# A change to a kernel

A Trainium2 kernel in raw Bass. Each change is traced through the code before it is run; then its result is given, and at the end why.

## The inputs

From the reference program:

~~~python
kernel_name = 'mk_decoder_preln_d2_seqx_r4_00baa5'
~~~

The reference program's inputs, by name, type and shape:

~~~text
x: float32 [2, 1024, 256]
ctx_768: float32 [2, 154, 192]
L0_attn_w_q: float32 [16, 16]
L0_attn_b_q: float32 [16, 16]
L0_attn_phi_q: float32 [16, 16]
L0_attn_w_k: float32 [16, 16]
L0_attn_b_k: float32 [16, 16]
L0_attn_phi_k: float32 [16, 16]
L0_attn_w_v: float32 [16, 16]
L0_attn_b_v: float32 [16, 16]
L0_attn_w_out: float32 [256]
L0_attn_b_out: float32 [256]
L0_xattn_ln1_g: float32 [256]
L0_xattn_ln1_b: float32 [256]
L0_xattn_ln2_g: float32 [192]
L0_xattn_ln2_b: float32 [192]
L0_xattn_Wq: float32 [256, 256]
L0_xattn_bq: float32 [256]
L0_xattn_Wk: float32 [192, 256]
L0_xattn_bk: float32 [256]
L0_xattn_Wv: float32 [192, 256]
L0_xattn_bv: float32 [256]
L0_xattn_Wo: float32 [256, 256]
L0_xattn_bo: float32 [256]
L0_ffn_gate_weight: float32 [8, 256]
L0_ffn_e_score_correction_bias: float32 [8]
L0_ffn_gate_proj: float32 [8, 128, 256]
L0_ffn_up_proj: float32 [8, 128, 256]
L0_ffn_down_proj: float32 [8, 256, 128]
L1_attn_q_w: float32 [256, 256]
L1_attn_q_b: float32 [256]
L1_attn_k_w: float32 [256, 256]
L1_attn_k_b: float32 [256]
L1_attn_v_w: float32 [256, 512]
L1_attn_v_b: float32 [512]
L1_attn_g_w: float32 [256, 512]
L1_attn_g_b: float32 [512]
L1_attn_o_w: float32 [512, 256]
L1_attn_o_b: float32 [256]
L1_xattn_Wq: float32 [256, 512]
L1_xattn_Wk: float32 [192, 512]
L1_xattn_Wv: float32 [192, 512]
L1_xattn_Wo: float32 [512, 256]
L1_xattn_bo: float32 [256]
L1_ffn_k0: bool [512, 1024]
L1_ffn_k1: bool [1024, 1024]
L1_ffn_k2: bool [1024, 256]
L1_ffn_s0: float32 []
L1_ffn_s1: float32 []
L1_ffn_s2: float32 []
~~~

## The kernel

This version passes the check below. Parts that the changes do not touch are left out, as marked.

~~~python
from contextlib import ExitStack
import itertools
import math
import numpy as np
import concourse.bass as bass
from concourse import mybir
from concourse.alu_op_type import AluOpType as ALU
ACT = mybir.ActivationFunctionType
F32 = mybir.dt.float32
F16 = mybir.dt.float16
BF16 = mybir.dt.bfloat16
U8 = mybir.dt.uint8
U32 = mybir.dt.uint32
AX_X = mybir.AxisListType.X
P = 128
B, S, D = 2, 1024, 256
NT = B * S // P
# ... lines 18 to 43 left out
        self.eng, self.sem, self.base, self.seen = eng, sem, 0, 0
# ... lines 45 to 51 left out
        self.before = self.base + self.seen
# ... lines 53 to 56 left out
def wait(eng, sem, n):
    if not (isinstance(n, int) and n <= 0):
        eng.wait_ge(sem, n)
QUADS, SLOTS, EXPS = 8, 9, 12
RING = 24
ROOT2 = math.sqrt(2.0)
QUADS, SLOTS, EXPS = 8, 9, 12
RING = 24
ROOT2 = math.sqrt(2.0)
QUADS, SLOTS, EXPS = 8, 9, 12
RING = 24
ROOT2 = math.sqrt(2.0)
PER_RADIAN = TABLE / (2 * math.pi)
QUADS, SLOTS, EXPS = 8, 9, 12
RING = 24
ROOT2 = math.sqrt(2.0)
PER_RADIAN = TABLE / (2 * math.pi)
QUADS, SLOTS, EXPS = 8, 9, 12
RING = 24
ROOT2 = math.sqrt(2.0)
PER_RADIAN = TABLE / (2 * math.pi)
def table_attention(nc, x, ins, early):
    with ExitStack() as ctx:
        sb = lambda n, s, d=F32: ctx.enter_context(nc.sbuf_tensor(f"t_{n}", s, d))
        signals = ctx.enter_context(Signals(nc))
        sem = lambda n: signals.new(f"t_{n}")
        ps = lambda n, s, d=F32: ctx.enter_context(nc.psum_tensor(f"t_{n}", s, d))
        ident = sb("ident", [P, P])
# ... lines 85 to 93 left out
        pT = sb("pT", [P, RING, 512])
# ... lines 95 to 129 left out
        GROUPS = QUADS // 2
# ... lines 131 to 217 left out
        def _(v):
# ... lines 219 to 226 left out
            def variances(b):
# ... lines 228 to 230 left out
                s0, s1, s2, s3 = (sm[:, k, tiles] for k in range(4))
# ... lines 232 to 235 left out
                v.scalar_tensor_tensor(s3, s1, 1.0 / D, s0, ALU.mult, ALU.add).then_inc(var_ready, 1)
# ... lines 237 to 243 left out
            def normalise(t0, t1, done):
                for t in range(t0, t1):
                    v.tensor_scalar(xn[:, t], x[:, t, :], sm[:, 2, t:t + 1], sm[:, 4, t:t + 1],
                                    ALU.subtract, ALU.mult).then_inc(done, 1)
# ... lines 248 to 328 left out
            def copy_o(g, j):
                v.wait_ge(weighed, SLOTS * g + LAST_SLOT[j] + 1)
# ... lines 331 to 346 left out
            def pre_o(n):
                t0, tiles, c0, wide = place_of(n)
# ... lines 349 to 356 left out
            def post_o(n):
                t0, tiles, c0, wide = place_of(n)
# ... lines 359 to 455 left out
        def _(a):
# ... lines 457 to 493 left out
            def copy_o(g, j):
                a.wait_ge(weighed, SLOTS * g + LAST_SLOT[j] + 1)
                if g:
                    a.wait_ge(ot_turned, 2 * (g - 1) + j + 1)
                a.copy(oT[:, j, :], ot[j][:]).then_inc(ot_copied, 1)
# ... lines 499 to 507 left out
            for h in range(2):
# ... lines 509 to 514 left out
                for c, (w, parts) in enumerate(((cosines, cos_parts), (sines, sin_parts))):
                    a.wait_ge(formed, 2 * h + 1 + c)
                    a.copy(parts[:, :, 0, 512 * h:512 * h + 512], piece(w)).then_inc(rounded, 1)
# ... lines 518 to 634 left out
CTX, CK = 154, 192
# ... lines 636 to 639 left out
class Rows:
    RING = 4
    def __init__(self, nc, ctx, signals, name, x, room):
        sb = lambda n, s, d=F32: ctx.enter_context(nc.sbuf_tensor(f"{name}_{n}", s, d))
        sem = lambda n: signals.new(f"{name}_{n}")
# ... lines 645 to 696 left out
    def high(self, a, n):
        if n % 2 == 0:
            a.wait_ge(self.nm_ready, n // 2 + 1)
        for t in (2 * n, 2 * n + 1):
            wait(a, self.turned, t - self.RING + 1)
            a.activation(self.xh[:, t % self.RING, 0, :], self.x[:, t, :], ACT.Identity, bias=self.sm[:, 0, t:t + 1], scale=self.sm[:, 3, t:t + 1]).then_inc(self.xh_ready, 1)
    def low(self, v, own, n):
# ... lines 704 to 706 left out
        for t in (2 * n, 2 * n + 1):
            v.wait_ge(own.sem, own.base + own.seen - 1 + t % 2)
            v.wait_ge(self.xh_ready, t + 1)
            wait(v, self.turned, t - self.RING + 1)
            v.tensor_tensor(self.xh[:, t % self.RING, 1, :], self.xn[:, t % 2, :], self.xh[:, t % self.RING, 0, :], ALU.subtract).then_inc(self.xn_ready, 1)
# ... lines 712 to 717 left out
    def copy(self, a, t, d):
        a.wait_ge(self.turned, t + 1)
        a.copy(self.tile(t), d.rearrange("p (c k) -> p c k", c=4)).then_inc(self.xT_ready, 1)
QSCALE = (512 // 8) ** -0.5 / WGAIN
class Opening:
    SPANS, FIRST = ((0, 4), (4, 10), (10, NT)), 2
    def __init__(self, signals, x, room):
        sem = lambda n: signals.new(f"op_{n}")
# ... lines 726 to 729 left out
        self.ident = room[:, 1280:1280 + P]
        self.qT = room[:, 1408:2432].rearrange("p (t c k) -> p t c k", t=2, c=4)
# ... lines 732 to 762 left out
    def normalise(self, a, t):
        a.wait_ge(self.nm_ready, 1 + sum(t >= n for n, _ in self.SPANS[1:]))
        wait(a, self.x_turned, t - 1)
        a.activation(self.xn[:, t % 2, :], self.x[:, t, :], ACT.Identity, bias=self.sm[:, 0, t:t + 1], scale=self.sm[:, 3, t:t + 1]).then_inc(self.normed, 1)
# ... lines 767 to 774 left out
    def high(self, a, t, ps):
        a.wait_ge(self.x_turned, t + 1)
        a.copy(self.xT[:, t % 2, 0:2, :], ps[:, 0:D].rearrange("p (c k) -> p c k", c=2)).then_inc(self.x_high, 1)
# ... lines 778 to 780 left out
    def project(self, t_, t, keys, psq):
        if t >= self.FIRST:
            t_.wait_ge(self.q_copied, t)
        t_.wait_ge(self.x_split, t + 1)
        for ec in range(4):
            for c in range(2):
                for px, pw in ((0, 0), (0, 1), (1, 0)):
                    last = t_.matmul(psq[:, P * ec:P * ec + P], keys.wq16[:, pw, c, P * ec:P * ec + P], self.xT[:, t % 2, 2 * px + c, :],
                                     start=(ec + c + px + pw == 0), stop=(c + px == 2), skip_group_check=True)
        last.then_inc(self.q_ready, 1)
    def copy_q(self, a, t, psq):
        a.wait_ge(self.q_ready, t + 1)
        a.mul(self.qT[:, t % 2].rearrange("p c k -> p (c k)"), psq[:], QSCALE).then_inc(self.q_copied, 1)
class Early:
    def __init__(self, nc, ctx, signals):
        sb = lambda n, s, d=F32: ctx.enter_context(nc.sbuf_tensor(f"ce_{n}", s, d))
# ... lines 797 to 822 left out
class Keys:
    NH, SLOTS = 8, 10
# ... lines 825 to 829 left out
        sb = lambda n, s, d=F32: ctx.enter_context(nc.sbuf_tensor(f"ck_{n}", s, d))
        sem = lambda n: signals.new(f"ck_{n}")
        self.kT = sb("kT", [P, 4, B * CTX])
# ... lines 833 to 852 left out
        self.ident = ahead.ident
        self.cT, self.ps = cT, psum
# ... lines 855 to 902 left out
        ps = self.ps[:, i % 2, :]
# ... lines 904 to 920 left out
    def step_high(self, a, i):
        kind, c = self.STEPS[i]
        a.wait_ge(self.prod, i + 1)
        if kind == "k":
            a.mul(self.kT[:, c, :], self.ps[:, i % 2, 0:B * CTX], 1.0 / WGAIN).then_inc(self.k_used, 1)
# ... lines 926 to 934 left out
    def step_product(self, t_, i):
        mm = t_.matmul
        kind, c = self.STEPS[i]
        ps = self.ps[:, i % 2, :]
# ... lines 939 to 971 left out
def single_attention(nc, x, ins, lent, keys, ahead, early, routes):
    SCALE = E1 ** -0.5
    PAIRS, RINGS = NT // 2, 4
    SPANS = ((0, 4), (4, 10), (10, NT))
    CHUNKS = ((0, P), (P, P), (2 * P, B * CTX - 2 * P))
    LO = Keys.LO_ROW
    THREE = ((0, 0), (0, 1), (1, 0))
    with ExitStack() as ctx:
        sb = lambda n, s, d=F32: ctx.enter_context(nc.sbuf_tensor(f"c0_{n}", s, d))
        signals = ctx.enter_context(Signals(nc))
        sem = lambda n: signals.new(f"c0_{n}")
        ps = lambda n, s, d=F32: ctx.enter_context(nc.psum_tensor(f"c0_{n}", s, d))
# ... lines 984 to 998 left out
        mx, rec = sb("mx", [P, 2, 2]), sb("rec", [P, 2, 2, 2])
        pn = sb("pn", [P, 2, 2, 2, P])
        pT = sb("pT", [P, 2, 2, 4, P], F16)
# ... lines 1002 to 1004 left out
        psx, pss, pst, pso, extra = ps("psx", [P, 512]), ps("pss", [P, 2, 512]), ps("pst", [P, 512]), ps("pso", [P, 512]), ps("extra", [P, 512])
        keys.borrow(ahead, early.cT, ps("keys", [P, 2, 512]))
        ident = keys.ident
# ... lines 1008 to 1018 left out
        scored, max_ready, exp_done, rec_ready, p_turned, p_high, p_split = (
            sem(n) for n in ("scored", "max_ready", "exp_done", "rec_ready", "p_turned", "p_high", "p_split"))
        out_ready, x_done = sem("out_ready"), sem("x_done")
# ... lines 1022 to 1032 left out
        def inside(p):
            return 0 <= p < PAIRS
        def two(a):
            return a.rearrange("p (b k) -> p b k", b=B)
        def tokens(k):
            c0, n = CHUNKS[k]
# ... lines 1039 to 1056 left out
        def _(g):
# ... lines 1058 to 1073 left out
            g.memset(pn[:, :, :, 1, :], 0.0).then_inc(made, 1)
# ... lines 1075 to 1087 left out
        def _(v):
# ... lines 1089 to 1129 left out
            def x_low(p):
                if inside(p):
                    v.wait_ge(x_high, p + 1)
                    v.tensor_tensor(xT[:, p % RINGS, 2:4, :], psx[:].rearrange("p (c k) -> p c k", c=2), xT[:, p % RINGS, 0:2, :], ALU.subtract).then_inc(x_split, 1)
            def maxima(p):
                if inside(p):
                    v.wait_ge(scored, p + 1)
                    wait(v, exp_done, p - 1)
                    v.tensor_reduce(mx[:, p % 2, :], two(pss[:, p % 2, 0:2 * CTX]), AX_X, ALU.max, negate=True).then_inc(max_ready, 1)
            def shares(p):
                if inside(p):
                    q = p % 2
                    v.wait_ge(exp_done, p + 1)
# ... lines 1143 to 1145 left out
            def p_low(p):
                if inside(p):
                    q = p % 2
                    v.wait_ge(p_high, p + 1)
                    v.tensor_tensor(pT[:, q, 1].rearrange("p s k -> p (s k)"), pst[:], pT[:, q, 0].rearrange("p s k -> p (s k)"), ALU.subtract).then_inc(p_split, 1)
            def add(p):
                if inside(p):
                    v.wait_ge(out_ready, p + 1)
                    v.wait_ge(rec_ready, p + 1)
                    for i in range(2):
                        t = 2 * p + i
                        last = v.scalar_tensor_tensor(x[:, t, :], pso[:, D * i:D * i + D], rec[:, p % 2, 1, i:i + 1], x[:, t, :], ALU.mult, ALU.add)
                    last.then_inc(x_done, 1)
            def woven(s):
                if s in WEIGH_OUT:
                    vo_low(WEIGH_OUT.index(s))
# ... lines 1162 to 1189 left out
            x_low(0)
# ... lines 1191 to 1204 left out
            v.scalar_tensor_tensor(row[r], extra[r, 0:B * CTX], SCALE, row_high[r], ALU.mult, ALU.subtract).then_inc(row_ready, 1)
            offsets(1)
            x_low(1)
            keys.low_of(v, 2)
            keys.low_of(v, 3)
            for s in STEPS:
# ... lines 1211 to 1213 left out
                p_low(s - 1)
                maxima(s + 1)
                if s >= 0:
                    x_low(s + 2)
# ... lines 1218 to 1243 left out
        def _(a):
# ... lines 1245 to 1247 left out
            def normalise(p):
                if inside(p):
                    a.wait_ge(nm_ready, 1 + sum(2 * p >= t0 for t0, _ in SPANS[1:]))
                    wait(a, x_turned, p - 1)
                    for t in (2 * p, 2 * p + 1):
                        a.activation(xn[:, t % 4, :], x[:, t, :], ACT.Identity, bias=sm[:, 0, t:t + 1], scale=sm[:, 3, t:t + 1]).then_inc(normed, 1)
            def high_x(p):
                if inside(p):
                    a.wait_ge(x_turned, p + 1)
                    wait(a, scored, p - RINGS + 1)
                    a.copy(xT[:, p % RINGS, 0:2, :], psx[:].rearrange("p (c k) -> p c k", c=2)).then_inc(x_high, 1)
# ... lines 1259 to 1264 left out
            def exps(p):
                if inside(p):
                    q = p % 2
                    a.wait_ge(max_ready, p + 1)
                    a.wait_ge(made, 6)
                    wait(a, p_turned, p - 1)
                    wait(a, rec_ready, p - 1)
                    for i in range(2):
                        flat = pn[:, q, i].rearrange("p s k -> p (s k)")
                        last = a.activation(flat[:, 0:CTX], pss[:, q, CTX * i:CTX * i + CTX], ACT.Exp, bias=mx[:, q, i:i + 1], scale=1.0, accum_out=flat[:, CTX:CTX + 1])
                    last.then_inc(exp_done, 1)
            def high_p(p):
                if inside(p):
                    a.wait_ge(p_turned, p + 1)
                    wait(a, out_ready, p - 1)
                    a.copy(pT[:, p % 2, 0].rearrange("p s k -> p (s k)"), pst[:]).then_inc(p_high, 1)
            def woven(s):
                if s in WEIGH_OUT:
                    b = WEIGH_OUT.index(s)
# ... lines 1284 to 1290 left out
            normalise(0)
# ... lines 1292 to 1296 left out
            normalise(1)
# ... lines 1298 to 1305 left out
            a.copy(c16[:, 0, 0, :], full[:, 0, :]).then_inc(c_high, 1)
# ... lines 1307 to 1319 left out
            a.mul(row_high[r], extra[r, 0:B * CTX], SCALE).then_inc(row_hi, 1)
            a.mul(row[0:1], extra[0:1, 0:B * CTX], SCALE).then_inc(row_hi, 1)
            high_x(1)
            normalise(2)
# ... lines 1324 to 1326 left out
            for s in STEPS:
                woven(s)
                exps(s + 1)
# ... lines 1330 to 1332 left out
                high_p(s)
                high_x(s + 3)
                normalise(s + 4)
# ... lines 1336 to 1346 left out
                if s in (7, 8):
                    for t in (2 * s - 14, 2 * s - 13):
                        routes.copy(a, t, TURNED[t % 2])
# ... lines 1350 to 1352 left out
        def _(t_):
            mm = t_.matmul
            def parted(d, pairs):
                todo = [(l[:, pl], r[:, pr]) for l, r in pairs for pl, pr in THREE]
                for n, (l, r) in enumerate(todo):
                    last = mm(d, l, r, start=(n == 0), stop=(n == len(todo) - 1))
                return last
            def turn_x(p):
                if inside(p):
                    t_.wait_ge(normed, 2 * p + 2)
                    wait(t_, x_split, p)
                    for c in range(2):
                        for i in range(2):
                            last = t_.transpose(psx[:, 2 * P * c + P * i:2 * P * c + P * i + P], xn[:, (2 * p + i) % 4, P * c:P * c + P], ident[:])
                    last.then_inc(x_turned, 1)
            def project(n):
                w = wk16 if n < 2 else wv16
                c = n % 2
                if n == 0:
                    t_.wait_ge(c_split, 2)
                    t_.wait_ge(in_split, 4)
                    t_.wait_ge(c_mid, 1)
                    t_.wait_ge(c_ends, 2)
                if n >= 2:
                    t_.wait_ge(in_split, 4)
                    t_.wait_ge(a_split, n - 1)
                parted(KV_BANK[n], [(w[0:r, :, ch, P * c:P * c + P], c16[0:r, :, ch, :]) for ch, r in ((0, P), (1, CK - P))]).then_inc(kv_made, 1)
            def score(p):
                if inside(p):
                    b, q, r = p // (PAIRS // B), p % 2, p % RINGS
                    t_.wait_ge(x_split, p + 1)
                    wait(t_, exp_done, p - 1)
                    for i in range(2):
                        d = pss[:, q, CTX * i:CTX * i + CTX]
                        for c in range(2):
                            for px, pw in THREE:
                                mm(d, xT[:, r, 2 * px + c, P * i:P * i + P], A[:, pw, c, b, :], start=(i + c + px + pw == 0), stop=False, skip_group_check=True)
                        last = mm(d, one16[:], row[:, CTX * b:CTX * b + CTX], start=False, stop=True, skip_group_check=True)
                    last.then_inc(scored, 1)
            def turn_p(p):
                if inside(p):
                    t_.wait_ge(exp_done, p + 1)
                    wait(t_, p_split, p)
                    if p == 0:
                        t_.wait_ge(kv_split, 3)
                    for k in range(4):
                        last = t_.transpose(pst[:, P * k:P * k + P], pn[:, p % 2, k // 2, k % 2, :], ident[:])
                    last.then_inc(p_turned, 1)
            def output(p):
                if inside(p):
                    b, q = p // (PAIRS // B), p % 2
                    t_.wait_ge(p_split, p + 1)
                    wait(t_, x_done, p)
                    if p % (PAIRS // B) == 0:
                        t_.wait_ge(vo_split, b + 1)
                    for i in range(2):
                        for k in range(2):
                            for pa, pw in THREE:
                                last = mm(pso[:, D * i:D * i + D], pT[:, q, pa, 2 * i + k, :], VO[:, pw, b, k, :],
                                          start=(i + k + pa + pw == 0), stop=(k + pa == 2), skip_group_check=True)
                    last.then_inc(out_ready, 1)
            def woven(s):
                if s in WEIGH_OUT:
                    weigh_out(WEIGH_OUT.index(s))
                for i in WOVEN.get(s, ()):
                    keys.step_product(t_, i)
            def weigh_out(b):
# ... lines 1420 to 1428 left out
                for n, (ec, (pv, pw)) in enumerate((ec, pp) for ec in range(2) for pp in THREE):
                    mm(d[:, 0:D], v16[:, pv, ec, CTX * b:CTX * b + P], wo16[:, pw, ec, :], start=(n == 0), stop=(n == 5), skip_group_check=True)
                mm(d[:, D:2 * D], keys.pick, bo16[:], start=False, stop=False, skip_group_check=True)
                for n, (ec, (pv, pw)) in enumerate((ec, pp) for ec in range(2) for pp in THREE):
                    last = mm(d[0:REST, D:2 * D], v16[:, pv, ec, CTX * b + P:CTX * b + CTX], wo16[:, pw, ec, :], start=False, stop=(n == 5), skip_group_check=True)
# ... lines 1434 to 1436 left out
            for k, (c0, n) in enumerate(CHUNKS):
                d, _ = tokens(k)
                t_.transpose(d[:, 0:P], early.cT[:, 0, c0:c0 + n], ident[:])
                last = t_.transpose(d[:, P:CK], early.cT[0:CK - P, 1, c0:c0 + n], ident[0:CK - P, 0:CK - P])
# ... lines 1441 to 1445 left out
            for c, r in ((0, P), (1, CK - P)):
                for k, (c0, n) in enumerate(CHUNKS):
                    last = t_.transpose(back(c)[:, c0:c0 + n], cn[0:n, k, P * c:P * c + r], ident[0:n, 0:n])
# ... lines 1449 to 1452 left out
            for ec in range(2):
                for dc in range(2):
                    last = mm(extra[:, 500 + ec:501 + ec], wq[:, dc, P * ec:P * ec + P], early.gain[:, dc, 1:2], start=(ec + dc == 0), stop=(dc == 1), skip_group_check=True)
            last.then_inc(qb_made, 1)
            project(0)
            project(1)
# ... lines 1459 to 1461 left out
            for c in range(2):
                parted(A_BANK[c], [(wqT16[:, :, ec, P * c:P * c + P], k16[:, :, ec, :]) for ec in range(2)]).then_inc(a_made, 1)
            t_.wait_ge(qb_ready, 1)
            for ec in range(2):
                last = mm(extra[0:LO + 1, 0:B * CTX], qb[:, ec, :], kfull[:, ec, :], start=(ec == 0), stop=(ec == 1))
# ... lines 1467 to 1470 left out
            for s in STEPS:
                score(s + 1)
                output(s - 2)
                if s == -1:
                    project(2)
                    project(3)
                woven(s)
                turn_p(s)
                turn_x(s + 3)
                if s == 7:
                    t_.wait_ge(lent.made, 5)
                    t_.wait_ge(vo_split, 2)
                    t_.wait_ge(x_split, PAIRS)
                if s in (7, 8):
                    for t in (2 * s - 14, 2 * s - 13):
                        routes.turn(t_, t, TURNED[t % 2], lent.id16, t - 1)
                if s == 9:
                    routes.logit(t_, 0, psl)
def headed_attention(nc, x, ins, keys, signs, rows, opening):
    NH, SLOTS = Keys.NH, Keys.SLOTS
# ... lines 1491 to 1497 stand in the diff
        sem = lambda n: signals.new(f"c1_{n}")
        ps = lambda n, s, d=F32: ctx.enter_context(nc.psum_tensor(f"c1_{n}", s, d))
        x_split = opening.x_split
# ... lines 1501 to 1514 stand in the diff
        STEPS = range(-1, NT + 4)
        def inside(t):
# ... lines 1517 to 1526 stand in the diff
            def weigh_rest(t):
# ... lines 1528 to 1534 stand in the diff
            own.link(g.memset(pn[:, :, NH, Keys.ONE_AT:Keys.ONE_AT + 1], 1.0))
            signs.identity(g, own)
            for s in STEPS:
                weigh_rest(s - 1)
                if s == 2:
                    opening.power(g, 2)
                signs.on_gpsimd(g, own, s)
                if s == 1:
                    rows.constants(g)
                if s in (10, 14):
                    rows.power(g, (s - 10) // 4)
        @block.vector
        def _(v):
            own = Tally(v, s_v)
            L = own.link
            def x_low(t):
                if inside(t) and t >= opening.FIRST:
                    opening.low(v, t, psx)
            def maxima(t, j):
                if inside(t):
                    if j == 0:
                        wait(v, exp_done, 3 * (t - 1))
                        v.wait_ge(two_scored, t + 1)
                    else:
# ... lines 1559 to 1565 stand in the diff
                    v.wait_ge(exp_done, 3 * (t + 1))
# ... lines 1567 to 1594 stand in the diff
                if s == 2:
                    opening.statistics(v, own, 2)
                    opening.spread(v, own, 2)
                if s == 4:
                    opening.offsets(v, 2)
                if s in (7, 8):
                    v.wait_ge(x_done, 2 * s - 12)
                    rows.statistics(v, own, 2 * s - 14, 2 * s - 12)
                if s == 9:
                    rows.spread(v, own, 0)
                if s == 11:
                    rows.offsets(v, 0)
                if s in (12, 13):
                    rows.low(v, own, s - 12)
# ... lines 1609 to 1618 left out
        def _(a):
            def normalise(t):
                if inside(t) and t >= opening.FIRST + 2:
                    opening.normalise(a, t)
            def high_x(t):
                if inside(t) and t >= opening.FIRST:
                    a.wait_ge(q_ready, t - 1)
                    opening.high(a, t, psx)
            def copy_q(t):
                if inside(t) and t >= opening.FIRST:
                    wait(a, scored, 2 * (t - 1))
                    wait(a, two_scored, t - 1)
                    opening.copy_q(a, t, psq)
            def exps(t, j):
                if inside(t):
                    q, k = t % 2, FIRST[j]
                    a.wait_ge(max_ready, 3 * t + j + 1)
                    if j == 0:
# ... lines 1637 to 1663 stand in the diff
                if s in (16, 17):
                    rows.high(a, s - 14)
                for t in TURN_AT.get(s, ()):
                    rows.copy(a, t, ROW_BANKS[t % 2])
        @block.tensor
        def _(t_):
            mm = t_.matmul
            three = ((0, 0), (0, 1), (1, 0))
            def turn_x(t):
                if inside(t) and t >= opening.FIRST:
                    opening.turn(t_, t, psx)
            def project(t):
                if inside(t) and t >= opening.FIRST:
                    opening.project(t_, t, keys, psq)
            def score(t):
                if inside(t):
# ... lines 1680 to 1726 stand in the diff
                    if t % 2:
                        t_.wait_ge(q_copied, NT)
                    rows.turn(t_, t, ROW_BANKS[t % 2], signs.id16, t - 1)
NE = 8
WSCALE = 64.0
NBLK, BT = 4, 512
class Lent:
    def __init__(self, nc, ctx, signals):
        sb = lambda n, s, d=F32: ctx.enter_context(nc.sbuf_tensor(f"gw_{n}", s, d))
        self.raw = sb("raw", [P, 3, 2048])
        self.parts = [sb(n, [P, 2, 2048], F16) for n in ("gate", "up", "down")]
        self.landed = [signals.new(f"gw_landed{j}") for j in range(3)]
        self.high_done, self.low_done = signals.new("gw_high_done"), signals.new("gw_low_done")
        self.id16 = sb("id16", [P, P], F16)
        self.limit, self.after = sb("limit", [P, NE]), sb("after", [P, NE, NE])
# ... lines 1742 to 1777 left out
class Routes(Rows):
    def __init__(self, nc, ctx, signals, x, room):
        super().__init__(nc, ctx, signals, "mr", x, room)
        sb = lambda n, s, d=F32: ctx.enter_context(nc.sbuf_tensor(f"mr_{n}", s, d))
        sem = lambda n: signals.new(f"mr_{n}")
# ... lines 1783 to 1785 left out
        self.s, self.sc = sb("s", [P, NT, NE]), sb("sc", [P, TPB, NE])
        self.grp, self.cnt4, self.cnt8, self.den = sb("grp", [P, TPB, 4]), sb("cnt4", [P, TPB, 4]), sb("cnt8", [P, TPB, NE]), sb("den", [P, TPB])
        self.gt, self.below = sb("gt", [P, TPB, NE, NE]), sb("below", [P, TPB, NE])
        self.cw16 = sb("cw16", [P, NT, 2, NE], F16)
# ... lines 1790 to 1807 left out
    def copy_weights(self, a, b, psw, lent):
        a.wait_ge(self.cw_turned, b + 1)
        a.copy(lent.cwT[0:2 * NE, BT * b:BT * b + BT], psw).then_inc(self.cwT_ready, 1)
# ... lines 1811 to 1826 left out
    def among(self, v, own, vals, n, top, lent):
# ... lines 1828 to 1833 left out
        own.mark(v.tensor_reduce(top, above, AX_X, ALU.add))
        L(v.tensor_reduce(below, above.rearrange("p t i j -> p t j i"), AX_X, ALU.add))
# ... lines 1836 to 1847 left out
    def choice(self, v, own, b, lent):
# ... lines 1849 to 1852 left out
        L(v.tensor_reduce(den[:], s, AX_X, ALU.add))
# ... lines 1854 to 1858 left out
def experts(nc, x, ins, lent, ahead, routes):
    with ExitStack() as ctx:
        sb = lambda n, s, d=F32: ctx.enter_context(nc.sbuf_tensor(f"m_{n}", s, d))
        signals = ctx.enter_context(Signals(nc))
        sem = lambda n: signals.new(f"m_{n}")
        ps = lambda n, s, d=F32: ctx.enter_context(nc.psum_tensor(f"m_{n}", s, d))
# ... lines 1865 to 1877 left out
        psx = shared.bitcast(F16)[:, 512:1024]
# ... lines 1879 to 1902 left out
        def _(v):
# ... lines 1904 to 1918 left out
            def add(b):
                v.wait_ge(down, (b + 1) * NE)
                for j in range(4):
                    ins_ = v.scalar_tensor_tensor(x[:, 4 * b + j, :], acc[:, j, :], 1.0 / WSCALE, x[:, 4 * b + j, :], ALU.mult, ALU.add)
                ins_.then_inc(added, 1)
# ... lines 1924 to 1928 left out
            for n in range(NBLK * NE):
# ... lines 1930 to 1935 left out
                if b + 1 < NBLK:
# ... lines 1937 to 1940 left out
                    if e in TILES_AT:
                        routes.low(v, own, 2 * (b + 1) + TILES_AT.index(e))
# ... lines 1943 to 1950 left out
        def _(a):
# ... lines 1952 to 1958 left out
            def high(n):
# ... lines 1960 to 1962 left out
                a.copy(hp[:, n % 3, 0, :], h[:, n % 2, :]).then_inc(hi_done, 1)
            gate(0)
            routes.copy_weights(a, 0, psw, lent)
            for n in range(1, NBLK * NE):
# ... lines 1967 to 1969 left out
                if b + 1 < NBLK:
                    t = TPB * (b + 1)
                    if e == TILES_AT[0]:
                        routes.high(a, 2 * b + 2)
                        routes.copy(a, t, psx)
                    if e == TILES_AT[1]:
                        routes.high(a, 2 * b + 3)
                        routes.copy(a, t + 1, psx)
                        routes.copy(a, t + 2, psx)
                    if e == LOGITS_AT:
                        routes.copy(a, t + 3, psx)
# ... lines 1981 to 1986 left out
        def _(t_):
            mm = t_.matmul
            t_.wait_ge(lent.made, 5)
            def gate_up(n):
                b, e, k = n // NE, n % NE, n % 2
                for w, d, s in ((gw, psg[:, k, :], g_ready), (uw, psu[:, k, :], u_ready)):
                    if n >= 2:
                        t_.wait_ge(silu_done if w is gw else h_ready, n - 1)
                    for c in range(2):
                        for px, pw in ((0, 0), (0, 1), (1, 0)):
                            last = mm(d, w[:, pw, 1024 * c + P * e:1024 * c + P * e + P], routes.block(b)[:, 2 * px + c, :],
# ... lines 1998 to 2006 left out
                mm(psc[:, 0, :], pick[:, e, :], cwT[:, BT * b:BT * b + BT], start=True, stop=True).then_inc(u_ready, 1)
            def project(n):
                b, e, k = n // NE, n % NE, n % 3
                t_.wait_ge(parts_done, n + 1)
                if n == 0:
                    t_.wait_ge(lent.low_done, 6)
                if e == 0 and b:
                    t_.wait_ge(added, b)
                for j in range(4):
                    for ph_, pw in ((0, 0), (0, 1), (1, 0)):
                        last = mm(acc[:, j, :], hp[:, k, ph_, P * j:P * j + P], dw[:, pw, D * e:D * e + D],
                                  start=(e == 0 and j % 2 == 0 and ph_ + pw == 0), stop=(e == NE - 1 and ph_ == 1), skip_group_check=True)
                last.then_inc(down, 1)
# ... lines 2020 to 2022 left out
            for n in range(2, NBLK * NE + 2):
# ... lines 2024 to 2027 left out
                if b + 1 < NBLK:
                    if e == TILES_AT[1]:
                        routes.turn(t_, t + 1, psx, id16, t + 1)
                    if e == LOGITS_AT:
                        routes.turn(t_, t + 3, psx, id16, t + 3)
                project(n - 2)
                if b + 1 < NBLK:
                    if e in TILES_AT:
                        routes.turn(t_, t + 2 * TILES_AT.index(e), psx, id16, t + 2 * TILES_AT.index(e))
# ... lines 2037 to 2040 left out
                if (b, e) == (NBLK - 1, 0):
                    t_.wait_ge(routes.xT_ready, NT)
# ... lines 2043 to 2045 left out
VC = VD + 1
# ... lines 2047 to 2068 left out
class Ahead:
    SPANS = ((0, 4), (4, 12), (12, NT))
# ... lines 2071 to 2073 left out
        sb = lambda n, s, d=F32: ctx.enter_context(nc.sbuf_tensor(f"ra_{n}", s, d))
        sem = lambda n: signals.new(f"ra_{n}")
# ... lines 2076 to 2079 left out
        self.ident = sb("ident", [P, P])
# ... lines 2081 to 2100 left out
        self.last = room[:, 4096:4096 + 1536]
# ... lines 2102 to 2172 left out
    def high(self, a, t, ps):
        a.wait_ge(self.turned, t + 1)
        a.copy(self.xT[:, 0:2, P * t:P * t + P], ps[:, 0:2 * P].rearrange("p (c k) -> p c k", c=2)).then_inc(self.high_done, 1)
# ... lines 2176 to 2189 left out
    def high_two(self, a, t, ps):
        a.wait_ge(self.turned, t + 2)
        a.copy(self.two(0, t), ps.rearrange("p (i c k) -> p i c k", i=2, c=2)).then_inc(self.high_done, 2)
# ... lines 2193 to 2215 left out
    def rotated_high_first(self, a, ps):
        parts, heads = self.parts_first(ps)
        a.wait_ge(self.rot_done, 1)
        a.copy(parts[:, :, :, 0:KD], heads).then_inc(self.rot_high, 1)
# ... lines 2220 to 2312 left out
def retention(nc, x, ins, ahead, opening, keys):
    with ExitStack() as ctx:
        sb = lambda n, s, d=F32: ctx.enter_context(nc.sbuf_tensor(f"r_{n}", s, d))
        signals = ctx.enter_context(Signals(nc))
        sem = lambda n: signals.new(f"r_{n}")
        ps = lambda n, s, d=F32: ctx.enter_context(nc.psum_tensor(f"r_{n}", s, d))
        psq, psv = ps("psq", [P, 512]), ps("psv", [P, 512])
        ptr = ps("ptr", [P, 512])
        pss = ps("pss", [P, 2, 512])
        pso = ps("pso", [P, 2, 512])
# ... lines 2323 to 2350 left out
        def inside(t):
            return 0 <= t < NT
        def turned_parts(t):
            return rot[:, t % ROTS] if t else ahead.rot0
        def upto(eng, s, n):
            if n > 0:
                eng.wait_ge(s, min(n, NT))
        STEPS = range(-2, NT + 3)
        FIRST = 4
# ... lines 2360 to 2417 left out
        def _(v):
# ... lines 2419 to 2433 left out
            def x_low(t):
                if inside(t) and t >= FIRST:
                    ahead.low(v, t, psq)
# ... lines 2437 to 2449 left out
            def centre(t):
                if inside(t):
# ... lines 2452 to 2457 left out
                    v.tensor_reduce(sm[:, q, 1, :], sq[:], AX_X, ALU.add).then_inc(sq_used, 1)
            def rotate(t):
                if inside(t) and t:
# ... lines 2461 to 2471 left out
                    v.tensor_tensor(psq[:], psq[:], rb[:], ALU.add).then_inc(rot_done, 1)
# ... lines 2473 to 2490 left out
            def add(t):
                if inside(t):
                    v.wait_ge(o_ready, t + 1)
                    v.scalar_tensor_tensor(x[:, t, :], psd[:, 256:512], 1.0 / GAIN, x[:, t, :], ALU.mult, ALU.add).then_inc(x_added, 1)
# ... lines 2495 to 2524 left out
        def _(a):
            def squares(t):
                if inside(t):
# ... lines 2528 to 2531 left out
                    a.copy(cen[:, q].rearrange("p (a h) d -> p a h d", a=2), heads[:, :, :, 0:VD]).then_inc(cen_done, 1)
                    wait(a, sq_used, t)
                    a.activation(sq[:].rearrange("p (a h) d -> p a h d", a=2), heads, ACT.Square, scale=VD ** -0.5).then_inc(sq_done, 1)
            def high(t, j):
                if inside(t):
# ... lines 2537 to 2539 left out
                    a.copy(att[:, t % 2, 0, 2 * j:2 * j + 2].rearrange("p h g m -> p (h g m)"), pss[:].rearrange("p j m -> p (j m)")).then_inc(hi_done, 1)
            def copy_turned(t, n, turned, done):
                if inside(t):
# ... lines 2543 to 2546 left out
                    a.copy(qkT[:, t % 2, which].rearrange("p a g m -> p (a g m)"), ptr16[:, 0:wide]).then_inc(done, 1)
            def rotated_high(t):
                if inside(t) and t:
# ... lines 2550 to 2552 left out
                    a.copy(turned_parts(t)[:, 0:2, :, 0:KD], psq[:].rearrange("p (a h d) -> p a h d", a=2, h=HR)).then_inc(rot_high, 1)
# ... lines 2554 to 2569 left out
            def z_high(t):
                if inside(t):
                    a.wait_ge(z_turned, t + 1)
                    wait(a, o_ready, t - 1)
                    a.copy(zT[:, t % 2, 0].rearrange("p c m -> p (c m)"), ptr[:]).then_inc(zhi_done, 1)
# ... lines 2575 to 2610 left out
        def _(t_):
            mm = t_.matmul
            t_.wait_ge(ahead.made, 3)
            def score(t, half):
                if inside(t):
                    q = t % 2
                    if half == 0:
                        t_.wait_ge(k_copied, t + 1)
                        wait(t_, lo_done, 2 * t)
                    else:
                        t_.wait_ge(lo_done, 2 * t + 1)
                    for g in range(4):
                        for j in range(2):
                            h = 2 * half + j
                            r = slice(32 * h, 32 * h + 32)
                            mm(pss[:, j, P * g:P * g + P], qkT[r, q, 1, g, :], qkT[r, q, 0, g, :], start=(g == 0), stop=False, skip_group_check=True)
                        for j in range(2):
                            h = 2 * half + j
                            r = slice(32 * h, 32 * h + 32)
                            last = mm(pss[:, j, P * g:P * g + P], qkT[r, q, 2, g, :], qkT[r, q, 0, g, :], start=False, stop=True, skip_group_check=True)
                    last.then_inc(scored, 1)
            def weigh(t):
                if inside(t):
# ... lines 2634 to 2640 left out
                    for g in range(4):
                        bank, c0 = g // 2, 4 * VC * (g % 2)
# ... lines 2643 to 2651 left out
            def project(t, d, c0, done):
                todo = [(xT[:, 2 * px + c, P * t:P * t + P], w16[:, pw, c, c0:c0 + 512]) for c in range(2) for px, pw in ((0, 0), (0, 1), (1, 0))]
                for i, (l, r) in enumerate(todo):
                    last = mm(d, l, r, start=(i == 0), stop=(i == len(todo) - 1))
                last.then_inc(done, 1)
# ... lines 2657 to 2671 left out
            def output(t):
                if inside(t):
                    q = t % 2
                    if t == 0:
                        t_.wait_ge(ahead.o_split, 1)
                        t_.wait_ge(ahead.b_ready, 1)
                    t_.wait_ge(z_split, t + 1)
                    wait(t_, x_added, t)
                    upto(t_, kept_state, t + 3)
                    todo = [(zT[:, q, pz, c, :], wo16[:, pw, c, :]) for c in range(4) for pz, pw in ((0, 0), (0, 1), (1, 0))]
                    todo += [(one16[:], b16[:, 0:D])]
                    for i, (l, r) in enumerate(todo):
                        last = mm(psd[:, 256:512], l, r, start=(i == 0), stop=(i == len(todo) - 1), skip_group_check=True)
                    last.then_inc(o_ready, 1)
# ... lines 2686 to 2725 left out
            for s in STEPS:
# ... lines 2727 to 2742 left out
                if s == NT:
                    t_.wait_ge(rot_low, NT)
                    t_.wait_ge(lo_done, 2 * NT)
# ... lines 2746 to 2753 left out
        sb = lambda n, s, d=F32: ctx.enter_context(nc.sbuf_tensor(f"fs_{n}", s, d))
        sem = lambda n: signals.new(f"fs_{n}")
# ... lines 2756 to 2815 left out
def signed_ffn(nc, x, ins, out, signs, rows, keys, room):
    with ExitStack() as ctx:
        sb = lambda n, s, d=F32: ctx.enter_context(nc.sbuf_tensor(f"f_{n}", s, d))
        signals = ctx.enter_context(Signals(nc))
        sem = lambda n: signals.new(f"f_{n}")
        ps = lambda n, s, d=F32: ctx.enter_context(nc.psum_tensor(f"f_{n}", s, d))
# ... lines 2822 to 2840 left out
        acc, psx = ps("acc", [P, 2, D]), ps("psx", [P, 2, 512], F16)
# ... lines 2842 to 2850 left out
        CHUNKS = (0, 4, 1, 5, 2, 6, 3, 7)
# ... lines 2852 to 2857 left out
        def raw_parts(b, i):
            n, bank = CHUNKS[i], tile_bank(b, i)
# ... lines 2860 to 2900 left out
        def _(v):
# ... lines 2902 to 2940 left out
            def add(b, j, bank):
                for t in (TPB * b + j, TPB * b + j + 1):
                    v.wait_ge(summed, TPB * b + j + 2)
                    v.scalar_tensor_tensor(x[:, t, :], bank[:, t % 2, :], signs.sign[:, 5:6], x[:, t, :], ALU.mult, ALU.add).then_inc(added, 1)
# ... lines 2945 to 3005 left out
        def _(a):
# ... lines 3007 to 3015 left out
            def token_high(b, i, j):
# ... lines 3017 to 3022 left out
                a.copy(tm[:, b % 2, 0, i, j], hf[i][j]).then_inc(t_high, 1)
# ... lines 3024 to 3027 left out
            def keep(u, done, into, freed, kept):
                a.wait_ge(done, u + 1)
                wait(a, freed, u - 1)
                a.copy(into[u % 2], halves(z[u % 2])).then_inc(kept, 1)
# ... lines 3032 to 3099 left out
        def _(t_):
            mm = t_.matmul
            def tile(b, i):
                n, bank = CHUNKS[i], tile_bank(b, i)
# ... lines 3104 to 3168 left out
            def sums(b, j, bank):
                if j % 2 == 0:
                    wait(t_, added, TPB * b + (j if bank is acc else 0))
# ... lines 3172 to 3261 left out
def laid_out(a):
    flat = lambda n, *axes: np.ascontiguousarray(a[n].transpose(*axes))
# ... lines 3264 to 3291 left out
~~~

## The check

Each version is built for the chip and then run in the instruction-level simulator with its race detector on. The run must end, and the outputs must be finite and agree with the reference within bounds. A version can fail by a data race, a semaphore race, a deadlock, NaN or inf, wrong values, a read of memory that it has not written, or a refusal by the build. The simulator fills memory that was never written with NaN and refuses most reads of bytes that still belong to an earlier tile.

## Change 1, to the kernel above

~~~diff
--- before.py
+++ after.py
@@ -1491,7 +1491,8 @@
     BANKS = ((0, 2, 4), (1, 3, 5), (6, 7))
     ORDER = (6, 1, 0, 3, 2, 7, 4, 5)
     FIRST = (2, 0, 1)
-    GROUPS = ((1, 4, 8), (0, 0, 4), (0, 8, 10))
+    RING, LAST = 5, NT - 1
+    GROUPS = ((3, 4, 8), (4, 0, 4), (0, 8, 10))
     with ExitStack() as ctx:
         sb = lambda n, s, d=F32: ctx.enter_context(nc.sbuf_tensor(f"c1_{n}", s, d))
         signals = ctx.enter_context(Signals(nc))
@@ -1501,14 +1502,15 @@
         qT, q_ready, q_copied = opening.qT, opening.q_ready, opening.q_copied
         mx, tot = sb("mx", [P, 2, 9]), sb("tot", [P, 2, 2, NH])
         pt, pn = sb("pt", [P, 2, NH, CTX]), sb("pn", [P, 2, SLOTS, P])
-        pT = sb("pT", [P, 2, 2, SLOTS, P], F16)
+        ph, pT = sb("ph", [P, 2, 2, SLOTS, P], F16), sb("pT", [P, 2, 2, SLOTS, P], F16)
         ident = opening.ident
-        psx, psq, pss, pst, pso = ps("psx", [P, 512]), ps("psq", [P, 512]), ps("pss", [P, 3, 512]), ps("pst", [P, 2, 512]), ps("pso", [P, 512])
+        psx, psq, pss, pso = ps("psx", [P, 512]), ps("psq", [P, 512]), ps("pss", [P, RING, 512]), ps("pso", [P, 512])
         s_v, s_g = sem("s_v"), sem("s_g")
         max_ready, exp_done = sem("max_ready"), sem("exp_done")
         six_scored, two_scored, scored = sem("six_scored"), sem("two_scored"), sem("scored")
         total_ready, main_weighed, rest_weighed, p_turned, p_high, p_split = (
             sem(n) for n in ("total_ready", "main_weighed", "rest_weighed", "p_turned", "p_high", "p_split"))
+        parted_high, parted, p_landed = sem("parted_high"), sem("parted"), [sem(f"p_landed{q}") for q in range(2)]
         out_ready, x_done = sem("out_ready"), sem("x_done")
         TURN_AT = {NT - 2: (0,), NT - 1: (1, 2), NT: (3,)}
         ROW_BANKS = (psx.bitcast(F16)[:, 512:1024], psq.bitcast(F16)[:, 0:512])
@@ -1517,10 +1519,16 @@
             return 0 <= t < NT
         def flat(a):
             return a.rearrange("p s k -> p (s k)")
+        def bank(t, k):
+            return (3 * t + FIRST.index(k)) % RING
         block = ctx.enter_context(nc.Block())
         @block.sync
         def _(sp):
             signs.load(sp, ins)
+            for t in range(LAST):
+                sp.wait_ge(parted, t + 1)
+                wait(sp, out_ready, t - 1)
+                sp.dma_start(pT[:, t % 2].rearrange("p a s k -> p (a s) k"), ph[:, t % 2].rearrange("p a s k -> p (a s k)"), transpose=True).then_inc(p_landed[t % 2], 16)
         @block.gpsimd
         def _(g):
             own = Tally(g, s_g)
@@ -1528,7 +1536,7 @@
                 if inside(t):
                     q = t % 2
                     g.wait_ge(total_ready, t + 1)
-                    wait(g, p_turned, 3 * (t - 1))
+                    wait(g, parted, t - 1)
                     rest = pn[:, q, NH:SLOTS, :].rearrange("p g (h k) -> p (g h) k", k=32)[:, :, 0:REST]
                     g.tensor_tensor(rest, pt[:, q, :, P:CTX], tot[:, q, 1, :].unsqueeze(2).broadcast_to((P, NH, REST)), ALU.mult).then_inc(rest_weighed, 1)
             own.link(g.memset(pn[:, :, NH:SLOTS, :], 0.0))
@@ -1559,7 +1567,7 @@
                         v.wait_ge(scored, 2 * t + 2)
                     k = FIRST[j]
                     n = len(BANKS[k])
-                    v.tensor_reduce(mx[:, t % 2, 3 * k:3 * k + n], pss[:, k, 0:n * CTX].rearrange("p (h k) -> p h k", k=CTX), AX_X, ALU.max, negate=True).then_inc(max_ready, 1)
+                    v.tensor_reduce(mx[:, t % 2, 3 * k:3 * k + n], pss[:, bank(t, k), 0:n * CTX].rearrange("p (h k) -> p h k", k=CTX), AX_X, ALU.max, negate=True).then_inc(max_ready, 1)
             def weigh(t):
                 if inside(t):
                     q = t % 2
@@ -1567,28 +1575,32 @@
                     wait(v, rest_weighed, t - 1)
                     v.reciprocal(tot[:, q, 1, :], tot[:, q, 0, :]).then_inc(total_ready, 1)
                     v.wait_ge(total_ready, t + 1)
-                    wait(v, p_turned, 3 * (t - 1))
+                    wait(v, parted, t - 1)
                     v.tensor_tensor(pn[:, q, 0:NH, :], pt[:, q, :, 0:P], tot[:, q, 1, :].unsqueeze(2).broadcast_to((P, NH, P)), ALU.mult).then_inc(main_weighed, 1)
+            def part_low(t):
+                if inside(t) and t < LAST:
+                    q = t % 2
+                    v.wait_ge(parted_high, t + 1)
+                    v.tensor_tensor(flat(ph[:, q, 1]), flat(pn[:, q]), flat(ph[:, q, 0]), ALU.subtract).then_inc(parted, 1)
             def p_low(t, j):
-                if inside(t):
-                    q = t % 2
-                    bank, a, b = GROUPS[j]
-                    v.wait_ge(p_high, 3 * t + j + 1)
-                    v.tensor_tensor(flat(pT[:, q, 1, a:b, :]), pst[:, bank, 0:P * (b - a)], flat(pT[:, q, 0, a:b, :]), ALU.subtract).then_inc(p_split, 1)
+                if t == LAST:
+                    b, s0, s1 = GROUPS[j]
+                    v.wait_ge(p_high, j + 1)
+                    v.tensor_tensor(flat(pT[:, t % 2, 1, s0:s1, :]), pss[:, b, 0:P * (s1 - s0)], flat(pT[:, t % 2, 0, s0:s1, :]), ALU.subtract).then_inc(p_split, 1)
             def add(t):
                 if inside(t):
                     v.wait_ge(out_ready, t + 1)
                     v.scalar_tensor_tensor(x[:, t, :], pso[:, 0:D], 1.0 / XSCALE, x[:, t, :], ALU.mult, ALU.add).then_inc(x_done, 1)
             for s in STEPS:
-                x_low(s + 1)
-                p_low(s - 2, 1)
+                maxima(s, 0)
                 weigh(s - 1)
-                add(s - 3)
-                p_low(s - 2, 2)
-                maxima(s, 0)
+                for j in range(3):
+                    p_low(s - 1, j)
                 maxima(s, 1)
-                p_low(s - 1, 0)
                 maxima(s, 2)
+                x_low(s + 2)
+                part_low(s - 1)
+                add(s - 4)
                 if s == 0:
                     signs.scales(v)
                 signs.on_vector(v, s - 1)
@@ -1637,27 +1649,33 @@
                         wait(a, main_weighed, t - 1)
                         wait(a, rest_weighed, t - 1)
                     for n, h in enumerate(BANKS[k]):
-                        last = a.activation(pt[:, q, h, :], pss[:, k, n * CTX:n * CTX + CTX], ACT.Exp,
+                        last = a.activation(pt[:, q, h, :], pss[:, bank(t, k), n * CTX:n * CTX + CTX], ACT.Exp,
                                             bias=mx[:, q, 3 * k + n:3 * k + n + 1], scale=1.0, accum_out=tot[:, q, 0, h:h + 1])
                     last.then_inc(exp_done, 1)
+            def part_high(t):
+                if inside(t) and t < LAST:
+                    q = t % 2
+                    a.wait_ge(main_weighed, t + 1)
+                    a.wait_ge(rest_weighed, t + 1)
+                    wait(a, p_landed[q], 16 * (t // 2))
+                    a.copy(flat(ph[:, q, 0]), flat(pn[:, q])).then_inc(parted_high, 1)
             def high_p(t, j):
-                if inside(t):
-                    q = t % 2
-                    bank, b0, b1 = GROUPS[j]
-                    a.wait_ge(p_turned, 3 * t + j + 1)
+                if t == LAST:
+                    b, s0, s1 = GROUPS[j]
+                    a.wait_ge(p_turned, j + 1)
                     if j == 0:
                         wait(a, out_ready, t - 1)
-                    a.copy(flat(pT[:, q, 0, b0:b1, :]), pst[:, bank, 0:P * (b1 - b0)]).then_inc(p_high, 1)
+                    a.copy(flat(pT[:, t % 2, 0, s0:s1, :]), pss[:, b, 0:P * (s1 - s0)]).then_inc(p_high, 1)
             for s in STEPS:
+                exps(s, 0)
                 high_x(s + 2)
-                high_p(s - 2, 2)
-                normalise(s + 4)
-                high_p(s - 1, 0)
-                exps(s, 0)
-                high_p(s - 1, 1)
+                part_high(s - 1)
+                for j in range(3):
+                    high_p(s - 1, j)
                 exps(s, 1)
                 exps(s, 2)
-                copy_q(s + 1)
+                normalise(s + 4)
+                copy_q(s + 2)
                 signs.on_scalar(a, s)
                 if s in (11, 12):
                     rows.high(a, s - 11)
@@ -1680,47 +1698,45 @@
                     b, q = t // TB, t % 2
                     t_.wait_ge(q_copied, t + 1)
                     for n, h in enumerate(ORDER):
-                        if n == 0:
-                            wait(t_, exp_done, 3 * t)
+                        k, c0 = next((k, CTX * hs.index(h)) for k, hs in enumerate(BANKS) if h in hs)
+                        if n < 3:
+                            wait(t_, exp_done, 3 * t + FIRST.index(k) - RING + 1)
                         if h == 7:
                             t_.wait_ge(six_scored, t + 1)
-                        k, c0 = next((k, CTX * hs.index(h)) for k, hs in enumerate(BANKS) if h in hs)
                         r = slice(64 * (h % 2), 64 * (h % 2) + 64)
-                        last = mm(pss[:, k, c0:c0 + CTX], qT[r, q, h // 2, :], keys.kT[r, h // 2, CTX * b:CTX * b + CTX],
+                        last = mm(pss[:, bank(t, k), c0:c0 + CTX], qT[r, q, h // 2, :], keys.kT[r, h // 2, CTX * b:CTX * b + CTX],
                                   start=(c0 == 0), stop=True, skip_group_check=True)
                         if h in (4, 5, 6, 7):
                             last.then_inc({6: six_scored, 7: two_scored}.get(h, scored), 1)
             def turn_p(t, j):
-                if inside(t):
-                    bank, a, b = GROUPS[j]
+                if t == LAST:
+                    b, s0, s1 = GROUPS[j]
                     if j == 0:
                         t_.wait_ge(main_weighed, t + 1)
-                        wait(t_, p_split, 3 * (t - 1) + 1 if t else 0)
-                    if j == 1:
-                        wait(t_, p_split, 3 * t)
                     if j == 2:
                         t_.wait_ge(rest_weighed, t + 1)
-                        t_.wait_ge(p_split, 3 * t + 2)
-                    for k in range(a, b):
-                        last = t_.transpose(pst[:, bank, P * (k - a):P * (k - a) + P], pn[:, t % 2, k, :], ident)
+                    for k in range(s0, s1):
+                        last = t_.transpose(pss[:, b, P * (k - s0):P * (k - s0) + P], pn[:, t % 2, k, :], ident)
                     last.then_inc(p_turned, 1)
             def output(t):
                 if inside(t):
                     b, q = t // TB, t % 2
-                    t_.wait_ge(p_split, 3 * (t + 1))
+                    if t < LAST:
+                        t_.wait_ge(p_landed[q], 16 * (t // 2 + 1))
+                    else:
+                        t_.wait_ge(p_split, 3)
                     wait(t_, x_done, t)
                     todo = [(pT[:, q, pa, k, :], keys.VO[:, pw, b, k, :]) for k in range(SLOTS) for pa, pw in three]
                     for n, (l, r) in enumerate(todo):
                         last = mm(pso[:, 0:D], l, r, start=(n == 0), stop=(n == len(todo) - 1))
                     last.then_inc(out_ready, 1)
             for s in STEPS:
-                turn_p(s - 1, 0)
-                turn_p(s - 1, 1)
-                project(s + 1)
-                output(s - 2)
+                score(s + 1)
+                project(s + 2)
                 turn_x(s + 3)
-                turn_p(s - 1, 2)
-                score(s + 1)
+                for j in range(3):
+                    turn_p(s - 1, j)
+                output(s - 3)
                 for t in TURN_AT.get(s, ()):
                     t_.wait_ge(signs.made, 1)
                     t_.wait_ge(x_split, NT)
~~~

### Trace

1. The hunks in order.
   - Constants: `RING, LAST = 5, NT - 1` are added. `GROUPS` gets new banks 3, 4, 0 with the same slot ranges.
   - Allocations: `ph` is added, fp16 `[P, 2, 2, SLOTS, P]`. `pst` goes and `pss` grows to five banks. Semaphores `parted_high`, `parted` and two `p_landed` are added.
   - `bank(t, k)` is added, and the sync engine issues one transposing DMA per tile 0..14, from `ph` to `pT`.
   - GpSimd `weigh_rest`: the wait moves from `p_turned` to `parted`.
   - Vector: `maxima` and `weigh` are edited, `part_low` is new, `p_low` runs for the last tile only, and the loop is reordered with `add(s - 4)`.
   - Scalar: `part_high` is new, `high_p` runs for the last tile only, and the loop is reordered.
   - Tensor: `score` uses ring banks, `turn_p` runs for the last tile only, `output` waits on `p_landed` or `p_split`, and the loop is reordered with `output(s - 3)`.

2. PSUM space. `psx`, `psq` and `pso` take one bank each and `pss` takes five. That makes eight 2 KiB banks, exactly what the Trainium skill's PSUM page gives per partition. `ph` adds 2*2*10*128*2 = 10240 bytes per partition. The SBUF total cannot be formed from the printed lines.

3. Is a ring bank overwritten too early? Group number G = 3t + `FIRST.index(k)` lands in bank G % 5, so its previous user is G - 5. `wait(t_, exp_done, 3 * t + FIRST.index(k) - RING + 1)` demands G - 4 exps, which is exactly group G - 5 finished.
   - Tile 0: all the counts are nonpositive.
   - Tile 2, banks 1, 2, 3: counts 2, 3, 4.
   - Tile 15, banks 0, 1, 2: counts 41, 42, 43.

   The heads with n < 3 are 6, 1 and 0, the first of each bank. They cover k = 2, 1, 0 and carry `start=(c0 == 0)`. Each exp follows its maximum through `max_ready`, so both readers are covered.

4. Heads 6 and 7 share a bank from two row tiles, and `t_.wait_ge(six_scored, t + 1)` still separates them. The other two banks hold only even or only odd heads. No collision appears there.

5. The last tile's transposes use banks 3, 4 and 0. Tile 14 has base 42 % 5 = 2 and used banks 2, 3, 4; tile 15 used 0, 1, 2. `turn_p(15, 0)` waits for `main_weighed` 16, behind `exp_done` 48. All score readers are finished by then.

6. Are the `ph` and `pT` slots reused safely? `part_high(t)` waits for `p_landed[q]` at 16 * (t // 2). For t = 2 that is 16, tile 0's landing; for t = 3 it is 16 on the other semaphore, tile 1's. The DMA of tile t waits for `out_ready` t - 1, so `output(t - 2)` has read `pT`. That output itself waited for the earlier landing, so one semaphore never has two DMAs in flight. `parted` follows `part_low`, which follows `part_high`, so the source is written before the DMA starts.

7. Operands of the transpose: 2-byte data, an SBUF destination, 128 partitions, issued from sync. All fit the DMA page's constraint table. The source is `[128, 2560]` and the destination `[128, 20, 128]`; whether the builder accepts that blocked form is not printed. The sync queue is the only transposing stream visible.

8. `pn` reuse: `weigh(t)` and `weigh_rest(t)` wait for `parted` t - 1, which is `part_low(t - 2)` done. For t = 15 the count is 14, and 15 increments exist. The padding of `pn` is written by `g.memset(pn[:, :, NH:SLOTS, :], 0.0)`, issued before the GpSimd loop.

9. A middle trip, s = 8, for progress.
   - PE: `score(9)` needs `q_copied` 10, from `copy_q(9)` in scalar step 7, and up to `exp_done` 25, from `exps(8, 0)` at the head of scalar step 8.
   - PE: `project(10)` needs `x_split` 11, from `x_low(10)` in vector step 8. That needs `high_x(10)` in scalar step 8, whose `turn_x(10)` ran in PE step 7.
   - PE: `output(5)` needs `x_done` 5, from `add(4)` in vector step 8, which needs `output(4)` of PE step 7.
   - Scalar: `part_high(7)` needs `weigh(7)`, placed after `maxima(8, 0)` and before the rest of the vector step.

   Nothing circles here.

10. First trips. At s = -1, `score(0)` runs and `turn_x(2)` follows. At s = 0, `high_x(2)`, `x_low(2)`, `project(2)` and `copy_q(2)` follow in turn. At s = 1 `score(2)` finds `q_copied` 3. `normalise(4)` at s = 0 needs `x_turned` 3, from `turn_x(2)`. The start closes.

11. The step where the last tile takes its special path, s = 16: does the new lag of `add` fit?
    - Vector queue: `weigh(15)`, then `p_low(15, 0..2)`, and only at the end `add(12)`, from `add(s - 4)`.
    - Scalar queue: `high_p(15, 0)` has `wait(a, out_ready, t - 1)`, that is `out_ready` 14.
    - PE queue: `turn_p(15, 0..2)`, then `output(13)`, from `output(s - 3)`.

    `out_ready` reaches 14 only with `output(13)`, one increment per tile from tile 0. `output(13)` has `wait(t_, x_done, t)`, so `x_done` 13. That count needs `add(0)` to `add(12)`.

12. Could `add(12)` have run earlier? `s - 4 == 12` gives s = 16 alone, and vector step 15 ended with `add(11)`, so `x_done` stands at 12. The vector queue is strict FIFO according to the Trainium skill's PSUM page, and its program stands at the wait `v.wait_ge(p_high, j + 1)` with j = 0. `p_high` has no other source, since `high_p` is gated by `if t == LAST`.

    The cycle is: vector `p_low(15, 0)` waits for `p_high` 1; scalar `high_p(15, 0)` waits for `out_ready` 14; PE `output(13)` waits for `x_done` 13; vector `add(12)` stands behind `p_low(15, 0)`. Every schedule reaches it.

13. Remaining places. Row transposes at s = 14 and 15 need `x_split` 16 (`x_low(15)`, s = 13) and `q_copied` 16 (`copy_q(15)`, s = 13), both available. `rows.statistics` at s = 7 and 8 needs `x_done` 2 and 4; `add(3)` and `add(4)` close those steps' preceding counts at 4 and 5. Lines 1609 to 1618 of the vector loop are left out and cannot be judged. The tail scores and ring reads showed no unordered access before the stop.

14. Weighing: the cycle at s = 16 is certain from the printed lines. A build refusal of the blocked DMA transpose, or lack of SBUF space, would come first but has no printed support. The forecast is a hang in the last-tile step.

Verdict before the run: it deadlocks (chance of passing: 4 in 100).

### Result

The version deadlocked.

~~~text
DeadlockException: Deadlock detected!
simulate(): machine quiescent with 49 timeline(s) still parked — deadlock:
  core 0 I-12731: parked on SemWait { wait: SyncWait { sync_type: semaphore, id: 159, ant_name: Some("c1_p_high"), wait_mode: sem_ge_imm, wait_value: Some(1), wait_reg: None }, receive_overhead_ns: 7 }
  core 0 I-13189: parked on SemWait { wait: SyncWait { sync_type: semaphore, id: 165, ant_name: Some("c1_out_ready"), wait_mode: sem_ge_imm, wait_value: Some(14), wait_reg: None }, receive_overhead_ns: 8 }
[cut]
~~~

## Trying a fix

Step 12 found this fault: `c1_p_high` 1 is vector `p_low(15, 0)`, and `c1_out_ready` 14 is scalar `high_p(15, 0)`; the message is cut after these. The repair must place `add(12)` ahead of `p_low(15, 0)`; its own `out_ready` 13 comes from PE step 15.

~~~diff
--- before.py
+++ after.py
@@ -1595,4 +1595,5 @@
                 maxima(s, 0)
                 weigh(s - 1)
+                add(s - 4)
                 for j in range(3):
                     p_low(s - 1, j)
@@ -1601,5 +1602,4 @@
                 x_low(s + 2)
                 part_low(s - 1)
-                add(s - 4)
                 if s == 0:
                     signs.scales(v)
~~~

`add(12)` now brings `x_done` to 13 before the vector queue meets `p_low(15, 0)`, so `output(13)` and then `high_p(15, 0)` can run. In every trip `add(s - 4)` needs only `output(s - 4)` of the preceding PE trip, which needs nothing later on the vector queue, and `add(15)` still runs at s = 19. No count or space changes. The remaining risk is a hidden fault: the blocked transpose's values or a left-out tail line. Chance of passing: 86 in 100.

The patched version passed the check.

The run confirms that with `add(s - 4)` ahead of the `p_low` loop the program ends, with outputs within bounds; it was not run on a chip. The patch cures the fault, and every wait and count stays. It gives up the late place of `add`: in every trip `maxima(s, 1)`, `x_low(s + 2)` and `part_low(s - 1)` now stand behind its `out_ready` wait.

## Why change 1 failed

The rule comes from the code, with the Trainium skill's PSUM page: VectorE's queue is strict FIFO, so an instruction behind an unmet wait does not run.

Before the change the vector loop placed `add(s - 3)` ahead of `p_low(s - 1, 0)`. So `add(12)` ran in trip 15, and `output(13)` followed in PE trip 15 from `output(s - 2)`, one trip before `high_p(15, 0)`.

A chip should hang too, since the same waits and queue order form the circle there; that is not run.

The trace in hindsight. The forecast was right. Steps 11 and 12 decided it by asking whether the later `add` still came before the last tile's path, and their numbers recount.

The result settles two doubts. Step 2 left the SBUF total open and step 7 left the builder's view of the blocked transpose open. The program built and ran into the deadlock, and the patched version keeps `ph` and that DMA and passes. Step 13 set aside the left-out tail of the vector loop, and the finding did not rest on it. The trace named no second fault, and none showed once the first was gone.

To carry over. When a loop is reordered and one stage gets a longer lag, walk the iteration where a special last-tile path runs. For each wait placed ahead of another call on the same in-order queue, check that its producers do not need that later call.
